# A change to a kernel

A Trainium2 kernel in raw Bass. Each change is traced through the code before it is run; then its result is given, and at the end why.

## The inputs

From the reference program:

~~~python
kernel_name = 'mk_decoder_postln_d2_seqx_r4_aec3b8'
~~~

The reference program's inputs, by name, type and shape:

~~~text
x: float32 [32, 128, 256]
ctx_1024: float32 [32, 128, 256]
mask_BxS2_bk0: bool [32, 128]
L0_attn_a_param: float32 [256]
L0_attn_w_in: float32 [8, 32, 32]
L0_attn_b_in: float32 [8, 32]
L0_attn_w_a: float32 [8, 32, 32]
L0_attn_b_a: float32 [8, 32]
L0_xattn_Wq: float32 [256, 256]
L0_xattn_Wk: float32 [256, 256]
L0_xattn_Wv: float32 [256, 256]
L0_ffn_wg: float32 [256, 8]
L0_ffn_w1: float32 [8, 256, 1024]
L0_ffn_b1: float32 [8, 1024]
L0_ffn_w2: float32 [8, 1024, 256]
L0_ffn_b2: float32 [8, 256]
L1_attn_wq: float32 [256, 2, 128]
L1_attn_wk: float32 [256, 2, 128]
L1_attn_wv: float32 [256, 2, 128]
L1_attn_wo: float32 [2, 128, 256]
L1_xattn_Wq: float32 [256, 256]
L1_xattn_bq: float32 [256]
L1_xattn_Wk: float32 [256, 256]
L1_xattn_bk: float32 [256]
L1_xattn_Wv: float32 [256, 256]
L1_xattn_bv: float32 [256]
L1_xattn_Wo: float32 [256, 256]
L1_xattn_bo: float32 [256]
L1_ffn_hasher_w: float32 [32, 256]
L1_ffn_keys: float32 [64, 32]
L1_ffn_values_down: float32 [64, 256, 32]
L1_ffn_values_up: float32 [64, 32, 256]
L1_ffn_scale: float32 [1]
~~~

## The kernel

This version passes the check below. Parts that the changes do not touch are left out, as marked.

~~~python
from contextlib import ExitStack
import numpy as np
import concourse.bass as bass
from concourse import mybir
F32 = mybir.dt.float32
BF16 = mybir.dt.bfloat16
F32R = mybir.dt.float32r
I32 = mybir.dt.int32
U8 = mybir.dt.uint8
ALU = mybir.AluOpType
ACT = mybir.ActivationFunctionType
AX = mybir.AxisListType.X
P = 128
B, S, D = 32, 128, 256
NC_ = D // P
UB = 2
T = UB * S
# ... lines 18 to 22 left out
SLOTS = E0 * CAP
# ... lines 24 to 79 left out
class Arena:
    def __init__(self, nc, start, tile, size):
        self.nc, self.start, self.tile, self.size, self.at = nc, start, tile, size, 0
    def reset(self, at=0):
        self.at = at
    def take(self, shape, rounded=None):
        n = int(np.prod(shape[1:]))
        if rounded:
            self.at = -(-self.at // 8) * 8
        assert self.at + n <= self.size, (self.at + n, self.size)
        self.at += n
        if rounded:
            return self.view(rounded, self.at - n, shape)
        return self.shaped(self.tile[:, self.at - n:self.at], shape)
    def view(self, name, at, shape):
        n = int(np.prod(shape[1:]))
        tile = self.nc.alloc_sbuf_tensor_at(name, [P, n], F32R, offset=self.start + 4 * at)
        return self.shaped(tile[:, :], shape)
    @staticmethod
    def shaped(ap, shape):
        if len(shape) > 2:
            names = "abcdef"[:len(shape) - 1]
            ap = ap.rearrange("p (" + " ".join(names) + ") -> p " + " ".join(names),
                              **dict(zip(names, shape[1:])))
        return ap
class Unit:
    def __init__(self, i, c, m=2):
        self.i, self.c, self.m = i, c, m
        self.fixed = isinstance(i, int)
    @property
    def n(self):
        return self.c if self.fixed else self.i * self.m + self.c
    def div(self, k):
        return self.c // k if self.fixed else self.i * (self.m // k) + self.c // k
    @property
    def p(self):
        return self.c % 2
    def back(self, k):
        return Unit(self.i, self.c - k, self.m)
    def at(self, k, count):
        u = self.back(k)
        return u if not u.fixed or 0 <= u.n < count else None
def pipelined(eng, count, lag, step, unroll=2, peel=0, first=0, tail=None):
    head = lag + 2
    head += (count - head) % unroll
    for t in range(first, head):
        step(Unit(0, t, unroll))
    with eng.Fori(0, (count - head - peel) // unroll) as i:
        for j in range(unroll):
            step(Unit(i, head + j, unroll))
    for t in range(count - peel, count + (lag if tail is None else tail)):
        step(Unit(0, t, unroll))
def done(eng, sem, u, per=1):
    if u.fixed and u.n < 0:
        return
    eng.wait_ge(sem, (u.n + 1) * per)
def landed(eng, sems, u, per=1):
    if u.fixed and u.n < 0:
        return
    eng.wait_ge(sems[u.p], (u.div(2) + 1) * (16 * per))
def landed4(eng, sems, u, per=1):
    if u.fixed and u.n < 0:
        return
    eng.wait_ge(sems[u.c % 4], (u.div(4) + 1) * (16 * per))
def decoder(nc, a, where, out):
    ctx = ExitStack()
    with ctx:
# ... lines 147 to 149 left out
        def sem(name):
            in_use.append(nc.alloc_semaphore(name))
            return in_use[-1]
        def sem2(name):
            return [sem(name + "_0"), sem(name + "_1")]
        psum = ctx.enter_context(nc.psum_tensor("psum", [P, 8, 512], F32))
        def bank(k):
            return psum[:, k, :]
# ... lines 158 to 160 left out
        cF_d = nc.dram_tensor("cF_d", [UNITS, P, NC_ * T], F32, kind="Internal").ap()
# ... lines 162 to 164 left out
        kv_d = nc.dram_tensor("kv_d", [UNITS, P, 2, NC_ * T], F32, kind="Internal").ap()
# ... lines 166 to 178 left out
        w = {n: arena_w.take([P, NC_, D]) for n in
             ("L0_xattn_Wq", "L0_xattn_Wk", "L0_xattn_Wv", "L1_attn_wq", "L1_attn_wk", "L1_attn_wv",
              "L1_attn_wo", "L1_xattn_Wk", "L1_xattn_Wv")}
# ... lines 182 to 199 left out
        arena_x = Arena(nc, -(-nc.sbuf_base // 32) * 32, sb("arena_x", [P, ARENA_X]), ARENA_X)
# ... lines 201 to 242 left out
        for name in ("L1_xattn_Wq", "L1_xattn_Wk", "L1_xattn_Wv", "L1_xattn_Wo"):
# ... lines 244 to 284 left out
        def setup_sync(sp):
            for dst, src in loads:
                sp.dma_start(dst, src).then_inc(s_const, 16)
            sp.wait_ge(s_zero, 1)
            for dst, src in diag:
                sp.dma_start(dst, src).then_inc(s_const, 16)
# ... lines 291 to 339 left out
        def ln_bn(dve, u, src, stats, sems):
            for b in range(UB):
                ins = nc.vector.bn_stats(stats[:, b, 0:6], src[:, b, :])
# ... lines 343 to 353 left out
        def ln_stats(dve, u, src, stats, sems):
            ln_bn(dve, u, src, stats, sems)
            ln_moments(dve, u, stats, sems)
            ln_eps(dve, u, stats, sems)
        def ln_apply(dve, u, src, dst, stats, sems):
            s_st, s_ag, s_rs, s_out = sems
            done(dve, s_rs, u)
            for b in range(UB):
                ins = nc.vector.tensor_scalar(dst[:, b, :], src[:, b, :], stats[:, b, 6:7], stats[:, b, 8:9],
# ... lines 363 to 368 left out
        def to_feature(dst, src):
            for c in range(NC_):
                for b in range(UB):
                    ins = nc.tensor.transpose(dst[:, c * T + b * S:c * T + (b + 1) * S],
                                              src[:, b, c * P:(c + 1) * P], ident)
            return ins
        def project_features(dst, name, src):
            for m in range(NC_):
                for c in range(NC_):
                    ins = nc.tensor.matmul(dst[:, m * T:(m + 1) * T], w[name][:, c, m * P:(m + 1) * P],
                                           src[:, c, :], start=(c == 0), stop=(c == NC_ - 1))
            return ins
        def project_rows(dst, name, src):
            for b in range(UB):
                for c in range(NC_):
                    ins = nc.tensor.matmul(dst[:, b * D:(b + 1) * D], src[:, c, b * S:(b + 1) * S],
                                           w[name][:, c, :], start=(c == 0), stop=(c == NC_ - 1))
            return ins
# ... lines 387 to 394 left out
        def low_part(dst, src, high):
            return nc.vector.tensor_tensor(dst, src, high.bitcast(F32), ALU.subtract)
# ... lines 397 to 415 left out
        arena_y.reset(12800)
# ... lines 417 to 420 left out
        a_in, a_inc, a_cst = sem2("a_in"), sem2("a_inc"), sem2("a_cst")
# ... lines 422 to 432 left out
        a_st = sem2("a_st")
        A_LAG = 6
        def a_sync(sp):
            def step(t):
                u0, u3, u4, u6 = (t.at(k, UNITS) for k in (0, 3, 4, 6))
                if u0:
                    done(sp, aT_x, u0.back(2))
                    sp.dma_start(A["x"][:, u0.p, :, :], x_u[u0.n]).then_inc(a_in[u0.p], 16)
                if u3:
                    done(sp, aT_c, u3.back(2))
                    sp.dma_start(A["cx"][:, u3.p, :, :], ctx_u[u3.n]).then_inc(a_inc[u3.p], 16)
                if u4:
                    done(sp, a_cF, u4)
                    sp.dma_start(cF_d[u4.n], A["cF"][:, u4.p].rearrange("p c t -> p (c t)")).then_inc(a_cst[u4.p], 16)
                if u6:
                    done(sp, a_x2, u6)
                    sp.dma_start(x2_u[u6.n], A["x2"][:, u6.p, :, :]).then_inc(a_st[u6.p], 16)
                if t.fixed and t.n == 2:
                    for dst, src in late:
                        sp.dma_start(dst, src).then_inc(s_late, 16)
                if t.fixed and t.n == UNITS:
                    m_weights(sp, Unit(0, 0))
                    m_weights(sp, Unit(0, 2))
                if t.fixed and t.n == UNITS + 1:
                    for k in range(2):
                        landed(sp, a_cst, Unit(0, 2 + k))
                    for k in range(4):
                        kv_load(sp, Unit(0, k, 4))
            pipelined(sp, UNITS, A_LAG, step)
        def a_tensor(pe):
            pe.wait_ge(s_vec, 1)
            pe.wait_ge(s_mask, 1)
            def project(dst, name, src, par=False):
                for m in range(NC_):
                    for c in range(NC_):
                        ws = w[name][:, c, m::2] if par else w[name][:, c, m * P:(m + 1) * P]
                        ins = nc.tensor.matmul(dst[:, m * T:(m + 1) * T], ws, src[:, c, :],
                                               start=(c == 0), stop=(c == NC_ - 1))
                return ins
            def step(t):
# ... lines 473 to 550 left out
                if t.fixed and t.n == UNITS + A_LAG - 2:
# ... lines 552 to 554 left out
                    kv_project(pe, Unit(0, 0, 4))
            pipelined(pe, UNITS, A_LAG, step)
        def a_scalar(act):
            act.wait_ge(s_setup, N_SETUP)
            act.wait_ge(a_init, 2)
            def step(t):
# ... lines 561 to 592 left out
                if u6:
                    done(act, aT_x2, u6)
                    done(act, a_logit, u6.back(2))
                    nc.scalar.activation(A["x2F"][:, u6.p], chunks(bank(0)), ACT.Copy).then_inc(a_x2F, 1)
                if u3:
                    done(act, aT_x1, u3)
                    done(act, a_q, u3.back(2))
                    nc.scalar.activation(A["x1F"][:, u3.p], chunks(bank(1)), ACT.Copy).then_inc(a_x1F, 1)
                if u6:
                    done(act, a_logit, u6)
                    nc.scalar.activation(logits[:, bass.ds(u6.n * UB, UB), :],
                                         bank(7)[:, 256:256 + UB * E0].rearrange("p (b e) -> p b e", e=E0),
                                         ACT.Copy).then_inc(a_lg, 1)
                if u4:
                    done(act, a_v, u4)
                    done(act, a_ret, u4.back(2))
                    nc.scalar.activation(A["v"][:, u4.p], seqs(bank(6)), ACT.Copy).then_inc(a_vs, 1)
                if u3:
# ... lines 611 to 613 left out
                    nc.scalar.activation(A["cF"][:, u3.p], chunks(bank(3)), ACT.Copy).then_inc(a_cF, 1)
                if u0:
                    done(act, aT_x, u0)
                    done(act, a_r1, u0.back(2))
                    nc.scalar.activation(A["xF"][:, u0.p], chunks(bank(2)), ACT.Copy).then_inc(a_xF, 1)
            pipelined(act, UNITS, A_LAG, step)
        def a_vector(dve):
            def bc(name, n):
                return table(name)[:, None, :].broadcast_to([P, n, S])
            def xpos(src, cos, sin, t1, t2, s_t):
                q = src.rearrange("p (c b s) -> p c b s", c=NC_, b=UB)
                nc.vector.tensor_tensor(t1.rearrange("p c (b s) -> p (c b) s", b=UB),
                                        src.rearrange("p (n s) -> p n s", s=S), bc(cos, NC_ * UB),
# ... lines 627 to 736 left out
        arena_x.reset()
        R["lane_oh"] = arena_x.take([P, KB, P])
        R["block_id"] = arena_x.take([P, KB, NB + 1])
        KV = {"kv": arena_x.take([P, 4, 2, NC_ * T])}
# ... lines 741 to 753 left out
        arena_y.reset(10240)
        KV["cF"] = arena_y.take([P, 4, NC_, T])
# ... lines 756 to 760 left out
        def r_vector(dve):
# ... lines 762 to 768 left out
            def first_max(src, m, oh):
                then(nc.vector.tensor_reduce(m, src, AX, ALU.max))
                then(nc.vector.tensor_tensor(R["eq"], src, over_e(m), ALU.is_equal))
# ... lines 772 to 822 left out
            for j in range(M_BEFORE):
                split_piece(dve, Unit(0, 0), 0, j)
# ... lines 825 to 832 left out
            pe.wait_ge(r_v, RV_ONEHOT)
            oh = R["oh"].rearrange("p c b e -> p (c b e)")
            nc.tensor.matmul(bank(0), table("before"), oh, start=True, stop=True)
            nc.tensor.matmul(bank(1), table("ones"), oh, start=True, stop=True).then_inc(r_rank, 1)
        def r_slot_rows(pe, part):
            pe.wait_ge(r_oh, 2 * (part + 1))
            n = KB // R_PARTS
            for k in range(part * n, (part + 1) * n):
                ins = nc.tensor.matmul(bank(6)[:, 0:NB + 1], R["lane_oh"][:, k, :], R["block_id"][:, k, :],
                                       start=(k == 0), stop=(k == KB - 1))
            if part == R_PARTS - 1:
# ... lines 844 to 850 stand in the diff
        def kv_project(pe, u):
            landed4(pe, kv_in, u)
            done(pe, kv_s, u.back(2), 2)
            project_features(bank(2 + 2 * u.p), "L1_xattn_Wk", KV["cF"][:, u.c % 4])
            project_rows(bank(3 + 2 * u.p), "L1_xattn_Wv", KV["cF"][:, u.c % 4]).then_inc(kv_p, 1)
        def kv_tensor(pe):
            for s, per in ((a_dec, 1), (a_vs, 1), (a_qr, 1), (a_qp, 2), (a_kt, 2), (a_r2, 1), (a_sc, 1),
                           (a_x1F, 1), (a_x2F, 1), (a_lg, 1)):
                pe.wait_ge(s, UNITS * per)
            for n in range(1, KV_FIRST):
                kv_project(pe, Unit(0, n, 4))
                if n == 1:
                    r_ranks(pe)
                if n == 5:
                    r_slot_rows(pe, 0)
                if n == 6:
# ... lines 867 to 872 stand in the diff
                done(act, kv_p, u)
                landed4(act, kv_st, u.back(4))
                nc.scalar.activation(KV["kv"][:, u.c % 4, 0], bank(2 + 2 * u.p), ACT.Copy).then_inc(kv_s, 1)
                nc.scalar.activation(KV["kv"][:, u.c % 4, 1], bank(3 + 2 * u.p), ACT.Copy).then_inc(kv_s, 1)
            for n in range(KV_FIRST):
                step(Unit(0, n, 4))
        def r_sync(sp):
            sp.wait_ge(s_setup, N_SETUP)
            for k in range(2):
                sp.wait_ge(a_cst[k], 16 * per_parity)
            sp.wait_ge(a_lg, UNITS)
            def step(t):
                u0, u2 = t.at(0, KV_FIRST), t.at(2, KV_FIRST)
                if u0 and u0.n >= 4:
                    kv_load(sp, u0)
                if u2:
                    done(sp, kv_s, u2, 2)
                    sp.dma_start(kv_d[u2.n], KV["kv"][:, u2.c % 4]).then_inc(kv_st[u2.c % 4], 16)
            for n in range(KV_FIRST + 2):
                step(Unit(0, n, 4))
# ... lines 893 to 897 left out
        MT = 512
        MS = MT // P
        TILES = SLOTS // MT
        HC = HID0 // P
        M = {}
        arena_y.reset()
        arena_x.reset()
        M["x"] = arena_x.take([P, 2, MS, D])
        M["y"] = arena_x.take([P, 2, MS, D])
        M["hr"] = arena_x.take([P, 4, MT])
        M["xF"] = arena_x.take([P, 2, 2, NC_, MT], "m_xF_parts")
        M["h"] = arena_x.take([P, 2, HC, MT], "m_h_parts")
        WN = NC_ * HID0
        M["w"] = arena_y.take([P, 2, 2, WN])
        M["w_high"] = arena_y.view("m_w_high", 0, [P, 2, 2, WN])
        M["w1_low"] = arena_y.take([P, 2, WN], "m_w1_low")
        M["w2_low"] = arena_x.take([P, 2, WN], "m_w2_low")
        M["piece"] = arena_y.take([P, WN // 4], "m_piece")
        b1_e = sb("b1_e", [P, 2, HC])
        m_w, m_b1 = sem2("m_w"), sem("m_b1")
# ... lines 918 to 924 stand in the diff
        PIECES, PW = 4, WN // 4
        def m_weights(sp, v):
            buf = (v.c // 2) % 2
            sp.dma_start(M["w"][:, buf, 0].rearrange("p (c h) -> p c h", c=NC_), w1_e[v.div(2)]).then_inc(m_w[buf], 16)
            sp.dma_start(M["w"][:, buf, 1].rearrange("p (c d) -> p c d", c=HC), w2_e[v.div(2)]).then_inc(m_w[buf], 16)
        def m_gpsimd(pool):
            for k in range(2):
                pool.wait_ge(a_st[k], 16 * per_parity)
            pool.wait_ge(r_rows, 1)
            for n in range(TILES):
                u = Unit(0, n)
                done(pool, m_T, u.back(2))
                for q in range(MS):
                    at = n * MS + q
                    nc.gpsimd.indirect_dma_start(
                        out=M["x"][:, u.p, q, :], out_offset=None, in_=x2_d.rearrange("b s d -> (b s) d"),
                        in_offset=bass.IndirectOffsetOnAxis(ap=slot_row[:, at:at + 1], axis=0),
                        ).then_inc(m_in[u.p], 16)
        def m_sync(sp):
            def step(t):
                v = t.back(-2)
                if t.c % 2 == 0 and not (t.fixed and not 2 <= t.n < TILES - 2):
                    done(sp, m_yp, t.back(1))
                    m_weights(sp, v)
                u = t.at(2, TILES)
# ... lines 950 to 955 stand in the diff
            def step(t):
                u = t.at(1, TILES)
                if t.fixed and t.n == 1:
                    for k in range(4):
                        pe.wait_ge(kv_st[k], 16 * ((KV_FIRST + 3 - k) // 4))
                if u:
                    wb = (u.c // 2) % 2
                    w1 = [x.rearrange("p (c h) -> p c h", c=NC_) for x in (M["w_high"][:, wb, 0], M["w1_low"][:, wb])]
                    w2 = [x.rearrange("p (c d) -> p c d", c=HC) for x in (M["w_high"][:, wb, 1], M["w2_low"][:, wb])]
                    pe.wait_ge(m_ws, (u.div(2) + 1) * 2 * PIECES)
                    done(pe, m_xF, u, 2)
                    for m in range(HC):
# ... lines 968 to 971 left out
                        for c in range(NC_):
                            ins = matmul_split(bank(2 + m % 4), [x[:, c, m * P:(m + 1) * P] for x in w1],
                                               [M["xF"][:, u.p, k, c, :] for k in range(2)], c == 0, c == NC_ - 1)
                        ins.then_inc(m_hp, 1)
                u0 = t.at(0, TILES)
                if u0:
                    landed(pe, m_in, u0, MS)
                    done(pe, m_xF, u0.back(1), 2)
                    for c in range(NC_):
                        for q in range(MS):
                            ins = nc.tensor.transpose(bank(c)[:, q * P:(q + 1) * P],
                                                      M["x"][:, u0.p, q, c * P:(c + 1) * P], ident)
                    ins.then_inc(m_T, 1)
                if u:
                    done(pe, m_y, u.back(1), 2)
                    for m in range(HC):
                        pe.wait_ge(m_hl, u.n * HC + (m + 1))
                        for q in range(MS):
                            ins = matmul_split(bank(6 + q // 2)[:, (q % 2) * D:(q % 2 + 1) * D],
                                               [M["h"][:, k, m, q * P:(q + 1) * P] for k in range(2)],
                                               [x[:, m, :] for x in w2], m == 0 and q % 2 == 0, m == HC - 1)
                    ins.then_inc(m_yp, 1)
            pipelined(pe, TILES, 1, step, unroll=4, peel=4)
        def m_scalar(act):
            def step(t):
                u = t.at(1, TILES)
                if u:
                    if u.c % 2 == 0:
                        act.wait_ge(m_b1, u.div(2) + 1)
                    for m in range(HC):
                        if m >= 4:
                            act.wait_ge(m_hl, u.n * HC + m - 3)
                        else:
                            done(act, m_hl, u.back(1), HC)
                        act.wait_ge(m_hp, u.n * HC + (m + 1))
                        nc.scalar.activation(M["hr"][:, m % 4, :], bank(2 + m % 4), ACT.Relu,
                                             bias=b1_e[:, (u.c // 2) % 2, m:m + 1]).then_inc(m_hs, 1)
                        if m == 0:
                            done(act, m_yp, u.back(1))
                        nc.scalar.activation(M["h"][:, 0, m, :], bank(2 + m % 4), ACT.Relu,
                                             bias=b1_e[:, (u.c // 2) % 2, m:m + 1]).then_inc(m_hh, 1)
                u0 = t.at(0, TILES)
                if u0:
                    done(act, m_T, u0)
                    done(act, m_hp, u0.back(2), HC)
                    for c in range(NC_):
                        nc.scalar.activation(M["xF"][:, u0.p, 0, c, :], bank(c), ACT.Copy).then_inc(m_xh, 1)
            pipelined(act, TILES, 1, step, unroll=4, peel=4)
        M_BEFORE = 4
        def split_piece(dve, v, which, k):
            buf, n = (v.c // 2) % 2, v.div(2) * (2 * PIECES) + (which * PIECES + k)
            at = slice(k * PW, (k + 1) * PW)
            low = (M["w1_low"], M["w2_low"])[which][:, buf, at]
            if not (v.fixed and n == 0):
                dve.wait_ge(m_ws, n)
            nc.vector.tensor_copy(M["piece"], M["w"][:, buf, which, at]).then_inc(m_wa, 1)
            dve.wait_ge(m_wa, n + 1)
            low_part(low, M["w"][:, buf, which, at], M["piece"]).then_inc(m_wb, 1)
            dve.wait_ge(m_wb, n + 1)
            nc.vector.tensor_copy(M["w_high"][:, buf, which, at], M["piece"].bitcast(F32)).then_inc(m_ws, 1)
        def m_vector(dve):
            def step(t):
                u = t.at(1, TILES)
                if u:
                    v = u.back(-2)
                    more = not (v.fixed and v.n >= TILES)
# ... lines 1038 to 1042 left out
                    for m in range(HC):
                        if m == 0:
                            done(dve, m_yp, u.back(1))
                        dve.wait_ge(m_hh, u.n * HC + (m + 1))
                        low_part(M["h"][:, 1, m, :], M["hr"][:, m % 4, :], M["h"][:, 0, m, :]).then_inc(m_hl, 1)
# ... lines 1048 to 1051 left out
                u0 = t.at(0, TILES)
                if u0:
                    done(dve, m_hp, u0.back(2), HC)
                    for c in range(NC_):
                        dve.wait_ge(m_xh, u0.n * NC_ + (c + 1))
                        low_part(M["xF"][:, u0.p, 1, c, :], bank(c), M["xF"][:, u0.p, 0, c, :]).then_inc(m_xF, 1)
                if u:
                    done(dve, m_yp, u)
                    landed(dve, m_st, u.back(2))
                    for k in range(2):
                        nc.vector.tensor_tensor(M["y"][:, u.p, 2 * k:2 * k + 2, :], seqs(bank(6 + k)),
                                                b2_b[:, bass.ds(u.div(2), 1), :].broadcast_to([P, 2, D]),
                                                ALU.add).then_inc(m_y, 1)
            for k in range(M_BEFORE, 2 * PIECES):
                split_piece(dve, Unit(0, 0), k // PIECES, k % PIECES)
            pipelined(dve, TILES, 1, step, unroll=4, peel=4)
        add("sync", m_sync)
        add("gpsimd", m_gpsimd)
        add("tensor", m_tensor)
        add("scalar", m_scalar)
        add("vector", m_vector)
# ... lines 1073 to 1078 stand in the diff
        C = {}
        for n in ("x2", "v", "x4"):
            C[n] = arena_y.take([P, 2, UB, D])
        C["x3"] = arena_y.take([P, 4, UB, D])
        C["y"] = arena_y.take([P, 2, TOP0, UB, D])
        C["x3F"] = arena_y.take([P, NC_, T])
        C["q"] = arena_y.take([P, 2, H1, T])
        C["k"] = arena_y.take([P, H1, T])
        C["t2q"] = arena_y.take([P, H1, T])
        C["t2k"] = arena_y.take([P, H1, T])
        C["e"] = arena_y.take([P, 2, UB * H1, S])
# ... lines 1090 to 1097 left out
        C_st3, C_st4 = sb("C_st3", [P, UB, 12]), sb("C_st4", [P, UB, 12])
        c_in, c_y, c_st = sem2("c_in"), sem2("c_y"), sem2("c_st")
        c_idx, c_mix, c_x3T, c_q, c_k, c_v, c_S, c_pT, c_o, c_wo = (
            sem("c_" + n) for n in ("idx", "mix", "x3T", "q", "k", "v", "S", "pT", "o", "wo"))
        c_x3F, c_q2, c_k2, c_vs, c_ex, c_pTs, c_os = (
            sem("c_" + n) for n in ("x3F", "q2", "k2", "vs", "ex", "pTs", "os"))
        c_qt, c_qr, c_kt, c_kr, c_mx, c_sub, c_sum, c_p = (
            sem("c_" + n) for n in ("qt", "qr", "kt", "kr", "mx", "sub", "sum", "p"))
        ln3 = [sem("ln3_" + n) for n in ("st", "ag", "rs", "out")]
        ln4 = [sem("ln4_" + n) for n in ("st", "ag", "rs", "out")]
        c_x3, c_x4 = ln3[3], ln4[3]
# ... lines 1109 to 1143 stand in the diff
                    sp.dma_start(C["x2"][:, u.p], x2_u[u.n]).then_inc(c_in[u.p], 16)
                u = t.at(5, UNITS)
                if u:
                    done(sp, c_x4, u)
                    sp.dma_start(x4_u[u.n], C["x4"][:, u.p]).then_inc(c_st[u.p], 16)
                if t.fixed and t.n == 0:
                    sp.dma_start(X["mask_u8"], a["mask"].rearrange("(a b) s -> a (b s)", a=1)
                                 .broadcast_to([P, B * S])).then_inc(x_mask_in, 16)
                if t.fixed and t.n == UNITS:
                    for k in range(4):
                        sp.wait_ge(kr_st[k], 16 * ((KV_REST + 3 - k) // 4))
                    for k in range(E_EARLY):
                        e_load(sp, Unit(0, k, 4))
# ... lines 1157 to 1169 left out
        def ln_result(act, u, src, dst, stats, sems):
            done(act, sems[2], u, 2)
            for b in range(UB):
                ins = nc.scalar.activation(dst[:, b, :], src[:, b, :], ACT.Identity, scale=stats[:, b, 8:9],
# ... lines 1174 to 1179 left out
            def step(t):
                u, u0, u1, u4 = t.at(0, UNITS), t.at(1, UNITS), t.at(2, UNITS), t.at(5, UNITS)
                if u4:
                    root_and_shift(pool, u4, C_st4, ln4)
                if u:
                    landed(pool, c_y, u.back(2), 4)
                    nc.gpsimd.tensor_copy(c_idx_t[:, u.p], slot_g[:, :, bass.ds(u.n * UB, UB)]).then_inc(c_idx, 1)
                    done(pool, c_idx, u)
                    carry(pool, 2)
                    done(pool, c_mix, u.back(2), 2)
                    carry(pool, 3)
                    for k in range(TOP0):
                        for b in range(UB):
                            nc.gpsimd.indirect_dma_start(
                                out=C["y"][:, u.p, k, b, :], out_offset=None, in_=y_d,
                                in_offset=bass.IndirectOffsetOnAxis(ap=c_idx_t[:, u.p, k, b:b + 1], axis=0),
                                ).then_inc(c_y[u.p], 16)
                if u0:
                    root_and_shift(pool, u0, C_st3, ln3)
                if u1:
                    rope_sum(u1, C["q"][:, u1.p], C["t2q"], c_qt, c_qr)
                    rope_sum(u1, C["k"], C["t2k"], c_kt, c_kr)
            pipelined(pool, UNITS, C_LAG, step, unroll=4)
# ... lines 1203 to 1209 stand in the diff
                for h in range(H1):
                    for c in range(NC_):
                        ins = nc.tensor.matmul(bank(k)[:, h * T:(h + 1) * T], w[name][:, c, h * P:(h + 1) * P],
# ... lines 1213 to 1218 stand in the diff
                    done(pe, c_x3F, u1.back(1))
                    to_feature(bank(0), C["x3"][:, u1.c % 4]).then_inc(c_x3T, 1)
                if u3:
                    done(pe, c_p, u3)
                    done(pe, c_pTs, u3.back(1))
                    for n in range(UB * H1):
                        ins = nc.tensor.transpose(bank(5)[:, n * S:(n + 1) * S], C["e"][:, u3.p, n, :], ident)
                    ins.then_inc(c_pT, 1)
                if u1:
                    done(pe, c_x3F, u1)
# ... lines 1229 to 1264 left out
                    ins.then_inc(c_v, 1)
                if u3:
                    done(pe, c_x4, u3.back(1))
                    done(pe, c_os, u3)
                    for b in range(UB):
                        nc.tensor.matmul(bank(7)[:, b * D:(b + 1) * D], ident, C["x3"][:, u3.c % 4, b, :],
                                         start=True, stop=False)
                        for h in range(H1):
                            ins = nc.tensor.matmul(bank(7)[:, b * D:(b + 1) * D], C["oF"][:, h, b * S:(b + 1) * S],
                                                   w["L1_attn_wo"][:, h, :], start=False, stop=(h == H1 - 1))
# ... lines 1275 to 1282 stand in the diff
                    done(act, c_v, u1.back(1))
                    nc.scalar.activation(C["x3F"], chunks(bank(0)), ACT.Copy).then_inc(c_x3F, 1)
                if u3:
                    done(act, c_pT, u3)
                    done(act, c_o, u3.back(1))
                    nc.scalar.activation(C["pT"], heads(bank(5)), ACT.Copy).then_inc(c_pTs, 1)
                if u4:
                    landed(act, c_st, u4.back(2))
                    ln_result(act, u4, seqs(bank(7)), C["x4"][:, u4.p], C_st4, ln4)
                if u1:
                    done(act, c_q, u1)
                    done(act, c_S, u1.back(2))
                    nc.scalar.activation(C["q"][64:P, u1.p], bank(1)[64:P, :].rearrange("p (h t) -> p h t", h=H1),
                                         ACT.Copy).then_inc(c_q2, 1)
# ... lines 1297 to 1305 left out
                if u3:
                    done(act, c_o, u3)
                    done(act, c_wo, u3.back(1))
                    nc.scalar.activation(C["oF"], chunks(bank(6)), ACT.Copy).then_inc(c_os, 1)
                if u1:
                    done(act, c_k, u1)
                    done(act, c_S, u1.back(1))
                    nc.scalar.activation(C["k"][64:P], bank(2)[64:P, :].rearrange("p (h t) -> p h t", h=H1),
                                         ACT.Copy).then_inc(c_k2, 1)
# ... lines 1315 to 1317 left out
                if u2:
                    done(act, c_sum, u2)
                    for n in range(UB * H1):
                        ins = nc.scalar.activation(C["e"][:, u2.p, n, :], C["e"][:, u2.p, n, :], ACT.Copy,
                                                   scale=C["rec"][:, n:n + 1])
                    ins.then_inc(c_p, 1)
                if u1:
                    done(act, c_v, u1)
                    done(act, c_o, u1.back(2))
                    nc.scalar.activation(C["v"][:, u1.p], seqs(bank(3)), ACT.Copy).then_inc(c_vs, 1)
            pipelined(act, UNITS, C_LAG, step, unroll=4)
        def c_vector(dve):
            def rope_products(src, dst, t2, s_t):
                s3 = heads(src)
# ... lines 1332 to 1387 left out
        arena_x.reset()
# ... lines 1389 to 1411 left out
        x_in, x_st = sem2("x_in"), sem2("x_st")
# ... lines 1413 to 1421 left out
        def seq_done(eng, s, u, b, per=1, k=None):
            if u.fixed and u.n < 0:
                return
            if b < 0:
                u, b = u.back(1), b + 2
                if u.fixed and u.n < 0:
# ... lines 1428 to 1430 left out
        def e_load(sp, u):
# ... lines 1432 to 1437 left out
            sp.dma_start(X["kv"][:, u.p], kv_d[u.n]).then_inc(x_in[u.p], 16)
# ... lines 1439 to 1441 left out
        def e_sync(sp):
            def step(t):
                u = t.at(0, UNITS)
                if u and not (u.fixed and u.n < E_EARLY):
                    e_load(sp, u)
                if t.fixed and t.n == 1:
                    for k in range(2):
                        sp.wait_ge(c_st[k], 16 * per_parity)
                    d_weights(sp)
                u = t.at(4, UNITS)
                if u:
                    e_store(sp, u)
                if t.fixed and t.n == UNITS - 1:
                    d_load(sp, Unit(0, 0, 4))
                    d_load(sp, Unit(0, 1, 4))
            pipelined(sp, UNITS, E_LAG, step, unroll=4, peel=4, tail=E_TAIL)
            e_store(sp, Unit(0, UNITS - 2, 4))
            for part, per in ((x_ks, 4), (x_vs, 1), (x_q, 1), (x_mask, 1), (x_xb, 1)):
                sp.wait_ge(part, UNITS * per)
            d_spread(sp, Unit(0, 0, 4), None)
        def e_gpsimd(pool):
            def step(t):
                u = t.at(3, UNITS)
                if u:
                    rstd(pool, u, X_st, ln5)
                u = t.at(0, UNITS)
                if u:
                    landed(pool, x_in, u, 2)
                    done(pool, x_r, u.back(4))
                    for b in range(UB):
                        ins = nc.gpsimd.tensor_tensor(X["xb"][:, u.c % 4, b, :], X["x4"][:, u.p, b, :], bo_b[:, :],
                                                      ALU.add)
                    ins.then_inc(x_xb, 1)
                    if t.fixed and t.n == 0:
                        pool.wait_ge(x_mask_in, 16)
                    seq_done(pool, x_S, u.back(2), 1)
                    done(pool, x_mkey, u.back(1))
                    carry(pool, 4)
                    nc.gpsimd.tensor_copy(X["mask"][:, u.p, :],
                                          X["mask_u8"][:, bass.ds(u.n * T, T)]).then_inc(x_mask, 1)
                    seq_done(pool, x_ex, u.back(2), 1, 2)
                    done(pool, x_mask, u)
                    carry(pool, 5)
                    nc.gpsimd.tensor_copy(X["mask_key"][:, u.p, :],
                                          mask_key[:, bass.ds(u.n * UB, UB)]).then_inc(x_mkey, 1)
            pipelined(pool, UNITS, E_LAG, step, unroll=4, peel=4, tail=E_TAIL)
        def e_output(pe, u):
            seq_done(pe, x_at, u, 1)
            project_rows(bank(6), "L1_xattn_Wo", X["aF"]).then_inc(x_wo, 1)
        D0, D1 = Unit(0, 0, 4), Unit(0, 1, 4)
        def e_tensor(pe):
# ... lines 1493 to 1544 left out
            def step(t):
                u0, u1, u2, u3 = (t.at(k, UNITS) for k in range(4))
                if t.fixed and t.n == 1:
# ... lines 1548 to 1596 left out
                if u0:
                    done(pe, x_xF, u0)
                    project_features(bank(6), "L1_xattn_Wq", X["x4F"]).then_inc(x_q, 1)
# ... lines 1600 to 1604 left out
        def e_scalar(act):
# ... lines 1606 to 1611 left out
            def less_rows(u, b):
                seq_done(act, x_mxT, u, b)
                seq_done(act, x_less, u.back(1), b, 2)
                nc.scalar.activation(X["mT"][:, b, :], bank(0)[:, 0:P], ACT.Copy).then_inc(x_mT, 1)
            def step(t):
# ... lines 1617 to 1634 left out
                if u0:
# ... lines 1636 to 1645 left out
                    nc.scalar.activation(X["x4F"], chunks(bank(6)), ACT.Copy).then_inc(x_xF, 1)
# ... lines 1647 to 1672 left out
        def e_vector(dve):
# ... lines 1674 to 1696 left out
            def step(t):
# ... lines 1698 to 1728 left out
                if t.fixed and 4 <= t.n < 8:
# ... lines 1730 to 1735 left out
                if t.fixed and UNITS - 4 <= t.n < UNITS:
# ... lines 1737 to 1750 left out
        arena_y.reset()
        arena_w.reset(N_KEEP)
# ... lines 1753 to 1774 left out
        arena_x.reset()
        K["w"] = arena_x.take([P, 2, WH, T])
        assert arena_x.at <= 4608
        arena_x.reset(4608)
# ... lines 1779 to 1782 left out
        d_in, d_st = sem2("d_in"), sem2("d_st")
        d_wst, d_wl = sem("d_wst"), sem2("d_wl")
# ... lines 1785 to 1829 left out
        def d_sync(sp):
            def step(t):
                u0, u1, u2, u3 = (t.at(k, UNITS) for k in range(4))
                if u0:
                    d_load(sp, u0)
                if t.fixed and t.n == 2:
                    e_store(sp, Unit(0, UNITS - 1, 4))
                if u3:
                    done(sp, d_out, u3)
                    sp.dma_start(out_u[u3.n], K["x5"][:, u3.c % 4]).then_inc(d_st[u3.p], 16)
                if u1:
                    d_spread(sp, u1, u2)
# ... lines 1842 to 1844 left out
        def d_gpsimd(pool):
            def step(t):
                u2, u3 = t.at(2, UNITS), t.at(3, UNITS)
                for s in range(SL):
                    if u2:
                        slice_done(pool, d_gh, u2, s)
                        slice_done(pool, d_up, u2, s - 4)
                        nc.gpsimd.tensor_tensor(K["gP"][:, s % 4, 1], K["g"][:, s % 2],
                                                K["gP"][:, s % 4, 0].bitcast(F32), ALU.subtract).then_inc(d_gl, 1)
                    if s == 1 and t.fixed and t.n == 2:
                        rstd(pool, Unit(0, UNITS - 1, 4), X_st, ln5)
                    if s == 3 and u3:
                        rstd(pool, u3, K_st, ln6)
# ... lines 1858 to 1862 left out
        def d_hash(pe, u, k):
            done(pe, d_xF, u)
            if u.fixed and u.n == 1:
# ... lines 1866 to 1880 left out
        def d_weights_turn(pe, u):
            done(pe, d_top, u, N_TOP)
            if u.fixed and u.n == 0:
# ... lines 1884 to 1886 left out
        def d_tensor(pe):
# ... lines 1888 to 1890 left out
            def up(u, s):
                slice_done(pe, d_gl, u, s)
                if u.fixed and u.n == 0 and s == 0:
                    pe.wait_ge(x_r, UNITS)
                if u.fixed and u.n == 1 and s == 0:
                    seq_done(pe, x_at, Unit(0, UNITS - 1), 1)
# ... lines 1897 to 1904 left out
            def step(t):
                u0, u1, u2, u3 = (t.at(k, UNITS) for k in range(4))
                for s in range(SL):
                    if u2:
# ... lines 1909 to 1911 left out
                        if u2.fixed and u2.n == 0 and s == 2:
                            seq_done(pe, x_ex, Unit(0, UNITS - 1), 1, 2)
# ... lines 1914 to 1927 left out
                    if s == 1 and t.fixed and t.n == 2:
                        e_output(pe, Unit(0, UNITS - 1, 4))
# ... lines 1930 to 1938 left out
        def d_take_turned(act, u, k):
# ... lines 1940 to 1942 left out
            nc.scalar.activation(K["x5F"][:, u.p], chunks(bank(k)), ACT.Copy).then_inc(d_xF, 1)
        def d_take_hash(act, u, k):
            done(act, d_h, u)
            done(act, d_sim, u.back(1))
            nc.scalar.activation(K["hF"], bank(k)[0:PD, 0:T], ACT.Copy).then_inc(d_hF, 1)
        def d_take_similar(act, u):
            done(act, d_sim, u)
            done(act, d_top, u.back(1), N_TOP)
            nc.scalar.activation(K["sim"], bank(1)[:, T:T + UB * NE1].rearrange("p (b e) -> p b e", b=UB),
                                 ACT.Copy).then_inc(d_sims, 1)
# ... lines 1953 to 1955 left out
        def d_high_x5(act, u):
            done(act, d_xF, u)
            slice_done(act, d_z, u.back(2), SL - 1)
            nc.scalar.activation(K["x5P"][:, u.p, 0], K["x5F"][:, u.p], ACT.Copy).then_inc(d_xh, 1)
        def d_take_weights(act, u):
            done(act, d_wTp, u)
            done(act, d_wst, u.back(1), 32)
            nc.scalar.activation(K["wT"], bank(1)[:, T + S:T + 2 * S], ACT.Copy).then_inc(d_wT, 1)
        def d_scalar(act):
            def high(u, s):
                slice_done(act, d_g, u, s)
                slice_done(act, d_up, u, s - 4)
                nc.scalar.activation(K["gP"][:, s % 4, 0], K["g"][:, s % 2], ACT.Copy).then_inc(d_gh, 1)
            def step(t):
                u0, u1, u2 = t.at(0, UNITS), t.at(1, UNITS), t.at(2, UNITS)
                for s in range(SL):
                    if u2:
                        slice_done(act, d_z, u2, s)
                        slice_done(act, d_t, u2, s - 2)
                        nc.scalar.activation(K["th"][:, s % 2], bank(2 + s % 4).rearrange("p (k t) -> p k t", k=2),
                                             ACT.Tanh,
                                             scale=0.5).then_inc(d_th, 1)
                        if s >= 1:
                            high(u2, s - 1)
                        if s == SL - 1:
                            high(u2, s)
                    if s == 1 and u1:
                        d_exp(act, u1)
                    if s == 3 and u1:
                        d_high_x5(act, u1)
                    if s == 5 and u1:
                        d_take_weights(act, u1)
                    if s == 5 and u0:
                        d_take_turned(act, u0, 0)
                    if s == 6 and u0:
                        d_take_hash(act, u0, 1)
                    if s == 7 and u0:
                        d_take_similar(act, u0)
            pipelined(act, UNITS, D_LAG, step, unroll=4, first=2)
        def choose(dve, u, part):
# ... lines 1996 to 2003 left out
            if part == 0:
                if u.fixed and u.n == 0:
# ... lines 2006 to 2047 left out
        def d_vector(dve):
            def step(t):
                u1, u2, u3 = t.at(1, UNITS), t.at(2, UNITS), t.at(3, UNITS)
                for s in range(SL):
# ... lines 2052 to 2064 left out
                    if s == 1 and t.fixed and t.n == 2:
                        e_residual(dve, Unit(0, UNITS - 1, 4))
                    if s == 2 and t.fixed and t.n == 2:
                        e_result(dve, Unit(0, UNITS - 1, 4))
# ... lines 2069 to 2108 left out
~~~

## The check

Each version is built for the chip and then run in the instruction-level simulator with its race detector on. The run must end, and the outputs must be finite and agree with the reference within bounds. A version can fail by a data race, a semaphore race, a deadlock, NaN or inf, wrong values, a read of memory that it has not written, or a refusal by the build. The simulator fills memory that was never written with NaN and refuses most reads of bytes that still belong to an earlier tile.

## Change 1, to the kernel above

~~~diff
--- before.py
+++ after.py
@@ -844,7 +844,7 @@
                 ins.then_inc(r_sums, 1)
         kv_in, kv_st = ([sem(f"{n}_{k}") for k in range(4)] for n in ("kv_in", "kv_st"))
         kv_p, kv_s = sem("kv_p"), sem("kv_s")
-        KV_FIRST = 9
+        KV_FIRST, KV_AHEAD, KV_EMPTY = 10, 4, 5
         def kv_load(sp, u):
             done(sp, kv_p, u.back(4))
             sp.dma_start(KV["cF"][:, u.c % 4].rearrange("p c t -> p (c t)"), cF_d[u.n]).then_inc(kv_in[u.c % 4], 16)
@@ -867,6 +867,7 @@
                     r_slot_rows(pe, 1)
                 if n == 7:
                     r_slot_rows(pe, 2)
+                if n == 8:
                     r_slot_rows(pe, 3)
         def kv_scalar(act):
             def step(u):
@@ -918,7 +919,7 @@
         m_in, m_T, m_xh, m_xF = sem2("m_in"), sem("m_T"), sem("m_xh"), sem("m_xF")
         m_hp, m_hs, m_hh, m_hl, m_yp, m_y = (sem("m_" + n) for n in ("hp", "hs", "hh", "hl", "yp", "y"))
         m_wa, m_wb, m_ws = sem("m_wa"), sem("m_wb"), sem("m_ws")
-        m_st = sem2("m_st")
+        m_st, kv_ahead = sem2("m_st"), sem("kv_ahead")
         y_t = y_d.rearrange("(n q p) d -> n p q d", p=P, q=MS)
         w1_e = a["L0_ffn_w1"].rearrange("e (c p) h -> e p c h", p=P)
         w2_e = a["L0_ffn_w2"].rearrange("e (c p) d -> e p c d", p=P)
@@ -950,6 +951,11 @@
                 if u:
                     done(sp, m_y, u, 2)
                     sp.dma_start(y_t[u.n], M["y"][:, u.p]).then_inc(m_st[u.p], 16)
+                if t.fixed and t.n == TILES - 1:
+                    done(sp, m_yp, Unit(0, TILES - 3))
+                    for k in range(KV_AHEAD):
+                        sp.dma_start(M["w2_low"][:, 0].rearrange("p (k n) -> p k n", k=KV_AHEAD)[:, k].bitcast(F32),
+                                     cF_d[KV_FIRST + k]).then_inc(kv_ahead, 16)
             pipelined(sp, TILES, 2, step, unroll=4, peel=4)
         def m_tensor(pe):
             pe.wait_ge(kv_s, 2 * KV_FIRST)
@@ -1073,6 +1079,7 @@
         def m_end(sp):
             for k in range(2):
                 sp.wait_ge(m_st[k], 16 * (TILES // 2))
+            sp.wait_ge(kv_ahead, 16 * KV_AHEAD)
         add("sync", m_end)
         run_layer()
         arena_y.reset()
@@ -1109,35 +1116,36 @@
         C_LAG = 5
         KV_REST = UNITS - KV_FIRST
         arena_x.reset(9216)
-        KV["cF_rest"] = arena_x.take([P, KV_REST, NC_, T])
+        KV["cF_rest"] = arena_x.take([P, KV_REST - KV_AHEAD, NC_, T])
+        arena_x.reset(18432)
+        KV["cF_ahead"] = arena_x.take([P, KV_AHEAD, NC_, T])
         arena_x.reset(13312)
         KV["kv_rest"] = arena_x.take([P, 4, 2, NC_ * T])
-        kr_in, kr_st = [sem(f"kr_in_{k}") for k in range(KV_REST)], [sem(f"kr_st_{k}") for k in range(4)]
+        kr_in, kr_st = [sem(f"kr_in_{k}") for k in range(KV_REST - KV_AHEAD)], [sem(f"kr_st_{k}") for k in range(4)]
         kr_p, kr_s = sem("kr_p"), sem("kr_s")
-        def kv_rest_load(sp, k):
-            sp.dma_start(KV["cF_rest"][:, k].rearrange("p c t -> p (c t)"),
-                         cF_d[KV_FIRST + k]).then_inc(kr_in[k], 16)
-        def kv_rest_tensor(pe):
-            for k in range(KV_REST):
-                pe.wait_ge(kr_in[k], 16)
-                done(pe, kr_s, Unit(0, k - 2), 2)
-                project_features(bank(4 + 2 * (k % 2)), "L1_xattn_Wk", KV["cF_rest"][:, k])
-                project_rows(bank(5 + 2 * (k % 2)), "L1_xattn_Wv", KV["cF_rest"][:, k]).then_inc(kr_p, 1)
-            pe.wait_ge(kr_s, 2 * KV_REST)
-        def kv_rest_scalar(act):
-            for k in range(KV_REST):
-                act.wait_ge(kr_p, k + 1)
-                landed4(act, kr_st, Unit(0, k - 4, 4))
-                for j in range(2):
-                    nc.scalar.activation(KV["kv_rest"][:, k % 4, j], bank(4 + 2 * (k % 2) + j),
-                                         ACT.Copy).then_inc(kr_s, 1)
-                act.wait_ge(kr_s, 2 * (k + 1))
-                act.dma_start(kv_d[KV_FIRST + k], KV["kv_rest"][:, k % 4]).then_inc(kr_st[k % 4], 16)
+        def kv_rest_project(pe, k):
+            if k < KV_AHEAD:
+                src = KV["cF_ahead"][:, k]
+            else:
+                src = KV["cF_rest"][:, k - KV_AHEAD]
+                pe.wait_ge(kr_in[k - KV_AHEAD], 16)
+            done(pe, kr_s, Unit(0, k - 2), 2)
+            project_features(bank(4 + 2 * (k % 2)), "L1_xattn_Wk", src)
+            project_rows(bank(5 + 2 * (k % 2)), "L1_xattn_Wv", src).then_inc(kr_p, 1)
+        def kv_rest_take(act, k):
+            act.wait_ge(kr_p, k + 1)
+            landed4(act, kr_st, Unit(0, k - 4, 4))
+            for j in range(2):
+                nc.scalar.activation(KV["kv_rest"][:, k % 4, j], bank(4 + 2 * (k % 2) + j),
+                                     ACT.Copy).then_inc(kr_s, 1)
+            act.wait_ge(kr_s, 2 * (k + 1))
+            act.dma_start(kv_d[KV_FIRST + k], KV["kv_rest"][:, k % 4]).then_inc(kr_st[k % 4], 16)
         def c_sync(sp):
             def step(t):
-                if t.fixed and t.n < 2:
-                    for k in ((0, 1), range(2, KV_REST))[t.n]:
-                        kv_rest_load(sp, k)
+                if t.fixed and t.n == 2:
+                    for k in range(KV_REST - KV_AHEAD):
+                        sp.dma_start(KV["cF_rest"][:, k].rearrange("p c t -> p (c t)"),
+                                     cF_d[KV_FIRST + KV_AHEAD + k]).then_inc(kr_in[k], 16)
                 u = t.at(0, UNITS)
                 if u:
                     done(sp, c_mix, u.back(2), 2)
@@ -1203,7 +1211,8 @@
         def heads(ap):
             return ap.rearrange("p (n s) -> p n s", s=S)
         def c_tensor(pe):
-            kv_rest_tensor(pe)
+            for k in range(KV_EMPTY):
+                kv_rest_project(pe, k)
             def project(u, k, name, s_out, read):
                 for r in read:
                     done(pe, r, u.back(1))
@@ -1213,6 +1222,10 @@
                                                C["x3F"][:, c, :], start=(c == 0), stop=(c == NC_ - 1))
                 ins.then_inc(s_out, 1)
             def step(t):
+                if t.fixed and t.n == 3:
+                    for k in range(KV_EMPTY, KV_REST):
+                        kv_rest_project(pe, k)
+                    pe.wait_ge(kr_s, 2 * KV_REST)
                 u1, u2, u3 = (t.at(k, UNITS) for k in (2, 3, 4))
                 if u1:
                     done(pe, c_x3, u1)
@@ -1275,8 +1288,12 @@
                     ins.then_inc(c_wo, 1)
             pipelined(pe, UNITS, C_LAG, step, unroll=4)
         def c_scalar(act):
-            kv_rest_scalar(act)
-            def step(t):
+            for k in range(KV_EMPTY):
+                kv_rest_take(act, k)
+            def step(t):
+                if t.fixed and t.n == 3:
+                    for k in range(KV_EMPTY, KV_REST):
+                        kv_rest_take(act, k)
                 u0, u1, u2, u3, u4 = (t.at(k, UNITS) for k in (1, 2, 3, 4, 5))
                 if u1:
                     done(act, c_x3T, u1)
~~~

### Trace

1. The hunks, in order.
 - `KV_FIRST` goes from 9 to 10, with new `KV_AHEAD = 4`, `KV_EMPTY = 5`.
 - `r_slot_rows(pe, 3)` moves from `n == 7` to a new `n == 8`.
 - New semaphore `kv_ahead`.
 - `m_sync` gets four DMAs from `cF_d[10..13]` into `M["w2_low"][:, 0]`.
 - `m_end` waits for `kv_ahead`.
 - `cF_rest` shrinks to 2 units; `cF_ahead` is taken at arena_x word 18432; `kr_in` shrinks to 2 semaphores. The project and take helpers are rewritten per k; the load helper goes, its DMA now standing in `c_sync`.
 - `c_sync` issues the `cF_rest` loads at `t.n == 2`.
 - `c_tensor` and `c_scalar` do k = 0..4 before their loops and k = 5 at `t.n == 3`; PE's `kr_s` wait moves there.

2. First part, KV_FIRST = 10. UNITS is 32/2 = 16, so KV_REST = 6. PE does n = 1..9 here, n = 0 having been done at the end of `a_tensor`. Part 3 at `n == 8` is inside `range(1, 10)`. The slot rows accumulate in bank 6 while `kv_project` uses banks 2 to 5, so the later part shares no bank with the projections.
 ACT runs n = 0..9, so `kv_s` ends at 20, and `pe.wait_ge(kv_s, 2 * KV_FIRST)` asks for 20. SP runs t = 0..11, loading n = 4..9 and storing n = 0..9.
 `kv_st` ends at 3, 3, 2, 2 stores. The wait formula gives (13-k)//4 = 3, 3, 2, 2. Equal.

3. Does the tenth unit's buffer meet the expert layer's data? `KV["cF"]` is arena_y 10240..12288. With HID0 = 1024 (WN = 2048), `w1_low` is 8192..12288, and its buffer 1 covers the cF buffers. Expert 1's split is issued in m_vector for u = 0. Before it, at t = 0, the vector engine waits for `m_xh`, which comes from ACT after `m_T`, which comes from PE after the `kv_s >= 20` wait. The reads are over. `KV["kv"]` stores are covered by PE's `kv_st` waits at `t.n == 1`, ahead of the matmuls that lead to writes of `h`.

4. Where is `M["w2_low"][:, 0]`? arena_x: x 2048, y to 4096, hr to 6144, xF 2*2*2*512 to 10240, h 2*8*512 to 18432, then w2_low 4096 words to 22528. HID0 is not printed, but arena_y gives 8192 + 4096 + 512 = 12800, which agrees with `arena_y.reset(12800)`. Buffer 0 is 18432..20480, cut in four pieces of 512 words. `cF_ahead` at 18432 with 4*2*256 = 2048 words is the same bytes in the same order, piece k for unit k. Both sides of each DMA are [P, 512] F32 after the bitcast, so no cast is asked of the HWDGE queue.

5. Is buffer 0 free then? Buffer index is `(u.c // 2) % 2`. With TILES a multiple of 4 (TILES is `SLOTS // MT`, and the `E0` and `CAP` behind `SLOTS` are left out; 16 fits eight experts), tiles TILES-4 and TILES-3 use buffer 0, and the last two use buffer 1. The wait is `m_yp >= TILES-2`, met by the last matmul of tile TILES-3. The Trainium skill's TensorE page says matmuls start and complete in program order, so all reads of that buffer are done. The vector engine's splits look two tiles ahead, so splits made during TILES-4 and TILES-3 write buffer 1, and `more` is false afterwards. `m_sync` reaches t = TILES-1 in its peeled tail as a fixed unit, once. Its own store wait on `m_y` for TILES-3 is already past, so no cycle arises.

6. Is the source written? SP itself waited in `r_sync` for `a_cst[k]` at `16 * per_parity`, so cF_d is complete. Four DMAs share `kv_ahead`, but the only wait is for the total of 64. The skill's DMA page warns about partial counts filling in for each other; a wait for the grand total of all issued increments is not open to that.

7. PE reads `cF_ahead` without a wait. `m_end` on SP waits for 64, then `run_layer()` closes the phase. Its body is left out; however, the C-phase gathers of `y_d` show no wait on `m_st` either and `m_end` alone waits for it, so the layer end appears to order the engines.

8. Is the F32 DMA into a tensor named for F32R legal? The destination is bitcast to F32 and the matmul in C reads the plain arena tile. The last F32R read of that buffer precedes the write. How the builder tests F32R operands per tensor is not printed; the risk remains but no line shows a refusal.

9. C-phase prologue: k = 0..3 need no load; k = 4 waits `kr_in[0] >= 16`, issued by SP at t = 2. Could SP be stuck before that? At t = 0 and 1, `u.back(2)` is negative, so `done` returns; at t = 2 the new block precedes the `c_mix` wait. `pipelined` with lag 5 has head 7 + 9 % 4 = 8, so t = 2 is fixed. SP gets there without waiting on PE. `cF_rest` is now 9216..10240, within its earlier span.

10. Banks: even k uses 4 and 5, odd k uses 6 and 7. k = 2 waits for `kr_s >= 2`, k = 4 for 6, k = 5 for 8. ACT gives 10 in its prologue, then 12 at its t = 3. The prologue no longer drains on PE. Until t = 3 only `u1` (unit 0 at t = 2) works, printed in banks 0, 1, 2 and 3. The scores for u2 begin at t = 3, after PE's `kr_s >= 12`; bank 5 transposes, banks 6 and 7 come with u3 at t = 4. No overlap in the printed lines.

11. Does the t = 3 wait close a cycle? PE at t = 3 waits for ACT's k = 5 take at the top of ACT's t = 3. ACT at t = 2 waits for unit 0's `c_x3T`, `c_q`, `c_k`, `c_v`, all issued by PE in its t = 2; the `back` waits are negative. Unit 1's layer norm needs the vector and pool engines, which show no need for PE's t = 3 that early (c_vector is left out). ACT's take waits `kr_p >= 6`, issued by PE just before its wait. `kr_st[1] >= 16` is ACT's own earlier store. It ends.

12. `kr_st` ends at 2, 2, 1, 1; SP's formula (9-k)//4 gives 2, 2, 1, 1. `e_load` into arena_x follows that, hence follows all reads of `cF_ahead`.

13. Could something land on 18432..20480 early in C? The one printed candidate is the `X["mask_u8"]` load at t = 0. Its place is left out. It holds 1024 words, and 17408..18432 is free for exactly that much, as is 20480 upward; no line shows an overlap. `kv_rest` ends at 13312 + 4096 = 17408, below `cF_ahead`.

14. Weighing: every count agrees, and the printed reuse of bytes and banks is ordered. The riskiest access is the DMA into `w2_low` buffer 0, closed by `done(sp, m_yp, Unit(0, TILES - 3))` before it and `sp.wait_ge(kv_ahead, 16 * KV_AHEAD)` after it. Residual doubt lies in the unseen place of `mask_u8` and the F32R tensor. The forecast is a pass.

Verdict before the run: it passes the check (chance of passing: 75 in 100).

### Result

The version read memory that it had not written, or went out of bounds.

~~~text
RuntimeError: Attempt to read data for sbuf tensor arena_x (id: 22) accessed memory that's potentially conflicting with
  - m_w2_low_53 (line 96, 
~~~

## Trying a fix

The message, cut after "line 96,", says that a read through arena_x met bytes belonging to m_w2_low. `view` makes that separate tensor over arena_x words 18432..22528 (2048 + 2048 + 2048 + 4096 + 8192 words lie before it). The change's DMAs write cF_d[10..13] through `M["w2_low"][:, 0]`; `bitcast(F32)` changes the dtype, not the owner. PE then reads words 18432..20480 as `KV["cF_ahead"]`, taken from arena_x, with no arena_x write between. Waits cannot cure this. The last write must go through the tensor that is read, as it does for `KV["cF_rest"]`. Changing the destination is enough: after `done(sp, m_yp, Unit(0, TILES - 3))` the old tile's buffer 0 is finished. No other printed line of the change has this slip.

~~~diff
--- before.py
+++ after.py
@@ -955,5 +955,5 @@
                     done(sp, m_yp, Unit(0, TILES - 3))
                     for k in range(KV_AHEAD):
-                        sp.dma_start(M["w2_low"][:, 0].rearrange("p (k n) -> p k n", k=KV_AHEAD)[:, k].bitcast(F32),
+                        sp.dma_start(arena_x.tile[:, 18432 + k * NC_ * T:18432 + (k + 1) * NC_ * T],
                                      cF_d[KV_FIRST + k]).then_inc(kv_ahead, 16)
             pipelined(sp, TILES, 2, step, unroll=4, peel=4)
~~~

The four DMAs now hand words 18432..20480 to arena_x, in the order in which `cF_ahead` reads them; each side stays [P, 512] in F32. `kv_rest` already reuses the bytes of `m_h_parts` through an arena_x write, so that handover is accepted. Counts, waits and space do not change. What remains is a fault that the first one hid: the unseen place of `mask_u8`, a left-out user of these words, or the split prologue. A pass is likely. Chance of passing: 84 in 100.

The patched version passed the check.

The run confirms that the four loads may be read once they are written through `arena_x`; the patched version was not run on a chip. Addresses, order and waits are unchanged, so the patch quiets the ownership check while the program moves the same bytes. It gives up no overlap and no part of the change. The word count leans on HID0 = 1024, which is not printed; step 4 infers it from `arena_y.reset(12800)`. No printed line shows another place to mend.

## Why change 1 failed

The rule comes from the stated check: most reads of bytes that still belong to an earlier tile are refused, so, outside the reads that it lets through, bytes must be read under the tensor that last wrote them. Before the change, `KV["cF_rest"]` was both loaded and read under `arena_x`.

The wait on `m_yp` precedes the overwrite and the total of 64 follows it; that PE's read comes after that total rests on `run_layer`, whose body is left out. A chip would probably read the right data even before the patch (not run); the patch satisfies ownership tracking rather than moving data.

The trace in hindsight. Step 4 is true but stopped short: "`cF_ahead` at 18432 with 4*2*256 = 2048 words is the same bytes in the same order". The sum is right, but equal bytes were taken to mean an equal tensor. Step 8 saw the two names, asked only whether F32R was legal, and took as reassurance "the matmul in C reads the plain arena tile", which is the reading half of the fault. `Arena.take` shows the difference: with `rounded` it returns `view`, a new tensor, and without it a slice of `self.tile`.

Step 7 slips on a side point: `m_end` is not alone in waiting on `m_st`, since `m_vector` has `landed(dve, m_st, u.back(2))`; only the last two stores are left to `m_end`. Step 14 looked for danger in the order of accesses, where the runs showed none.

To carry over. When a load is moved ahead into bytes that another phase holds under a name made by `alloc_sbuf_tensor_at`, check that the write and the later read go through the same tensor, not merely the same offsets.
